# A change to a kernel

A Trainium2 kernel in raw Bass. Each change is traced through the code before it is run; then its result is given, and at the end why.

## The inputs

The reference program's inputs, by name, type and shape:

~~~text
L0_attn_x: float32 [8, 512, 128]
L0_attn_wq_w: float32 [128, 128]
L0_attn_wq_b: float32 [128]
L0_attn_wk_w: float32 [128, 128]
L0_attn_wk_b: float32 [128]
L0_attn_wv_w: float32 [128, 128]
L0_attn_wv_b: float32 [128]
L0_ffn_weight: float32 [128, 128]
L0_ffn_bias: float32 [128]
L0_ffn_delta_w: float32 [128, 4]
L0_ffn_delta_act: float32 [1]
~~~

## The kernel

This version passes the check below. Parts that the changes do not touch are left out, as marked.

~~~python
from contextlib import ExitStack
import numpy as np
import concourse.bass as bass
from concourse import mybir
F32 = mybir.dt.float32
BF16 = mybir.dt.bfloat16
U32 = mybir.dt.uint32
ALU = mybir.AluOpType
ACT = mybir.ActivationFunctionType
AX = mybir.AxisListType
B, S, D, H = 8, 512, 128, 16
HD = D // H
P = 128
T = S // P
# ... lines 15 to 18 left out
PARTS = 3
PROD = PARTS * PARTS * HD
SROWS = 96
MROWS = SROWS + PARTS
VW = 32
BLK = 32
NB = D // BLK
BANKS = 3
# ... lines 27 to 32 left out
BETA = 4.0
RANGE = 0.5
LN2 = float(np.log(2.0))
EXPO = 0x7F800000
# ... lines 37 to 50 stand in the diff
OUT = dict(copy=2, turn=4, add=6)
def macaron_kernel(nc, x, wq, bq, wk, bk, wv, bv, w, bias, delta_w, delta_act, ident_in, rope_in, out):
    xv = x.rearrange("b (t p) d -> b p t d", p=P)
    ov = out.rearrange("b (t p) d -> p b t d", p=P)
    scratch_q = nc.dram_tensor("parts_q", [2, PARTS, HD, H, S], BF16).ap()
    scratch_k = nc.dram_tensor("parts_k", [2, HD, PARTS, H, S], BF16).ap()
    with ExitStack() as ctx:
        def sb(name, shape, dt=F32):
            return ctx.enter_context(nc.sbuf_tensor(name, shape, dt))
        def sem(name):
            return ctx.enter_context(nc.semaphore(name))
        xres = sb("xres", [P, B * T * D])
        ident = sb("ident", [P, P])
# ... lines 64 to 74 stand in the diff
        biasp = sb("biasp", [PARTS, PARTS, 2 * D], BF16)
        ones3 = sb("ones3", [PARTS, P], BF16)
        wtmp = sb("wtmp", [P, 4, D])
        wtiny = sb("wtiny", [P, 8, NB])
# ... lines 79 to 84 left out
        feat = {n: [sb(f"feat_{n}{i}", [P, H, S], BF16) for i in range(2)] for n in "qk"}
        vfeat = [sb(f"vfeat{i}", [P, T, H, VW]) for i in range(2)]
        probs = sb("probs", [P, US, 2 * S])
        outT = sb("outT", [P, S])
        recip = sb("recip", [P, T, UH])
        onorm = sb("onorm", [P, T, UH, HD])
        negmax = sb("negmax", [P, G, UH * T])
# ... lines 92 to 98 stand in the diff
        qkparts = [sb(f"qkparts_{n}", [P, PARTS, S], BF16) for n in "qk"]
        def norm_buffers(n):
            return dict(stats=sb(f"stats_{n}", [P, T, 6]), mv=sb(f"mv_{n}", [P, T, 2]), ve=sb(f"ve_{n}", [P, T]),
                        rstd=sb(f"rstd_{n}", [P, T]), nm=sb(f"nm_{n}", [P, T]), nb=sb(f"nb_{n}", [P, T]),
                        xn=sb(f"xn_{n}", [P, T * D]))
        def ffn_buffers(n):
            return norm_buffers(n) | dict(
                amax=sb(f"amax_{n}", [P, 5, T * NB]), xs=sb(f"xs_{n}", [P, T * D]), xc=sb(f"xc_{n}", [P, T * D]),
                p2=sb(f"p2_{n}", [P, T * D]), magic=sb(f"magic_{n}", [P, T * D]), xq=sb(f"xq_{n}", [P, T * D], BF16),
                xqT=sb(f"xqT_{n}", [P, S], BF16))
        bufs = {"f1": ffn_buffers("f1"), "f2": ffn_buffers("f2"), "pj": norm_buffers("pj")}
        st = ctx.enter_context(nc.psum_tensor("st", [P, BANKS, S], F32))
        sc = ctx.enter_context(nc.psum_tensor("sc", [P, BANKS, S], F32))
        ot = ctx.enter_context(nc.psum_tensor("ot", [P, S], F32))
        misc = ctx.enter_context(nc.psum_tensor("misc", [P, S], F32))
        miscb = misc[:, :].bitcast(BF16)
        x_loaded = [sem(f"x_loaded{b}") for b in range(B)]
        w_loaded = sem("w_loaded")
        bias_loaded = sem("bias_loaded")
        consts_loaded = sem("consts_loaded")
        init_vec = sem("init_vec")
        init_ones = sem("init_ones")
        init_act = sem("init_act")
        init_pe = sem("init_pe")
# ... lines 123 to 132 left out
        x_attended = sem("x_attended")
        max_split = sem("max_split")
        max_turned = sem("max_turned")
        max_rows = sem("max_rows")
# ... lines 137 to 147 stand in the diff
        qk_low = sem("qk_low")
        parts_out = sem("parts_out")
        feat_loaded = [sem(f"feat_loaded{g}") for g in range(G)]
        stored = sem("stored")
        LN = {n: dict(stats=sem(f"{n}_stats"),
                      rstd=sem(f"{n}_rstd"),
                      norm=sem(f"{n}_norm")) for n in ("f1", "f2", "pj")}
        FF = {n: dict(scale=sem(f"{n}_scale"),
                      scaled=sem(f"{n}_scaled"),
                      expo=sem(f"{n}_expo"),
                      quant=sem(f"{n}_quant"),
                      turned=sem(f"{n}_turned"),
                      xqT=sem(f"{n}_xqT"),
                      mul=sem(f"{n}_mul"),
# ... lines 162 to 168 stand in the diff
            return isinstance(b, int)
        def has(b):
            return not known(b) or 0 <= b < B
        def after(value):
            return not known(value) or value > 0
        def bank(j):
            return j % BANKS if j < 2 * STEPS - 1 else 1
        def back(j):
            return next(n for n in range(1, 2 * BANKS) if bank((j - n) % (2 * STEPS)) == bank(j))
        def hurried(n, b):
# ... lines 179 to 185 stand in the diff
        def xb(b, lo=0, n=T * D):
            if known(b):
                return xres[:, b * T * D + lo:b * T * D + lo + n]
            return xres[:, bass.ds(b * (T * D) + lo, n)]
# ... lines 190 to 197 left out
        def turns(b, par, s, n, key, first, i=None, later=0):
            table = dict(f1=FFN1, f2=FFN2, pj=PROJ)[n]
            step = (table[key] if i is None else table[key][i]) + later
            out = [(nb, npar) for nb, npar in turns_of_batch(b, par, s, step, first) if not known(nb) or (n, nb) not in FIRST]
            for (name, nb), own in FIRST.items():
                if known(b) and name == n:
                    step = (own[key] if i is None else own[key][i]) + later
                    out += [turn for turn in turns_of_batch(b, par, s, step, first) if turn[0] == nb]
            return out
# ... lines 207 to 216 left out
                slot(b, b % 2)
        block = ctx.enter_context(nc.Block())
        @block.sync
        def _(sp):
# ... lines 221 to 244 stand in the diff
                        sp.wait_ge(feat_loaded[g], FEATS * b)
                for a in range(PARTS):
                    for i in range(2):
                        if a == 0:
                            sp.wait_ge(qk_high, 2 * b + i + 1)
                        if a == 1:
                            sp.wait_ge(qk_mid, 2 * b + i + 1)
                        if a == 2:
                            sp.wait_ge(qk_low, 2 * b + i + 1)
                        dst = scratch_q[par, a] if i == 0 else scratch_k[par, :, a]
                        sp.dma_start(dst.rearrange("d h s -> h d s"), qkparts[i][:, a, :]).then_inc(parts_out, 16)
            def load_features(b, par, half):
                if half == 0:
                    if known(b) and b < 2:
                        sp.wait_ge(init_act, ACT_STEPS - 1 + b)
                if after(32 * b):
                    sp.wait_ge(max_loaded[half], 32 * b)
                if half == 0:
                    sp.wait_ge(parts_out, 96 * (b + 1))
                for g in (2 * half, 2 * half + 1):
# ... lines 265 to 267 left out
                    for c in range(PARTS):
                        sp.dma_start(feat["q"][par][c:PROD:PARTS, heads, :].rearrange("r h s -> r (h s)"),
                                     q).then_inc(feat_loaded[g], 16)
                        sp.dma_start(feat["k"][par][PARTS * HD * c:PARTS * HD * (c + 1), heads, :]
                                     .rearrange("r h s -> r (h s)"), k).then_inc(feat_loaded[g], 16)
            def store(b):
                sp.wait_ge(FF["f2"]["added"], b + 1)
                dst = ov[:, b] if known(b) else ov[:, bass.ds(b, 1)].rearrange("p o t d -> p (o t) d")
# ... lines 276 to 281 stand in the diff
                        for nb, npar in turns(b, par, s, "pj", "load", 2, i=half):
                            load_features(nb, npar, half)
                    for nb, npar in turns_of_batch(b, par, s, FFN2["store"], -1):
                        store(nb)
            slots(sp, slot)
            sp.wait_ge(stored, 16 * B)
        @block.gpsimd
        def _(pool):
# ... lines 290 to 306 left out
            def set_up():
                pool.wait_ge(bias_loaded, BIASES)
                link(nc.gpsimd.tensor_scalar(biasin[:, D:2 * D], biasin[:, D:2 * D], 0.5, None, ALU.mult))
                c = slice(0, 2 * D)
# ... lines 311 to 314 left out
                link(nc.gpsimd.tensor_scalar(biasr[:, 1, c], biasp[:, 0, c], ident[0:PARTS, 0:1], None, ALU.mult))
                link(nc.gpsimd.tensor_scalar(biasr[:, 0, c], biasp[:, 1, c], ident[0:PARTS, 1:2], None, ALU.mult))
                link(nc.gpsimd.tensor_tensor(biasr[:, 0, c], biasr[:, 0, c], biasr[:, 1, c], ALU.add))
                link(nc.gpsimd.tensor_scalar(biasr[:, 1, c], biasp[:, 2, c], ident[0:PARTS, 2:3], None, ALU.mult))
                link(nc.gpsimd.tensor_tensor(bias3[:, c], biasr[:, 0, c], biasr[:, 1, c], ALU.add))
                assert done[0] == BIAS_STEP
            def rstd(n, b):
                k, s = bufs[n], LN[n]
                pool.wait_ge(s["stats"], 3 * b + 3)
                if after(b):
                    pool.wait_ge(s["norm"], b)
                nc.gpsimd.tensor_tensor(k["rstd"][:, :], k["ve"][:, :], nhalf[:, :], ALU.pow).then_inc(s["rstd"], 1)
                pool.wait_ge(s["rstd"], 2 * b + 1)
                nc.gpsimd.tensor_tensor(k["nb"][:, :], k["nm"][:, :], k["rstd"][:, :], ALU.mult).then_inc(s["rstd"], 1)
            def blocks(ap):
                return ap.rearrange("p (n k) -> p n k", k=BLK)
            def per_block(ap):
                return ap.unsqueeze(2).broadcast_to([P, T * NB, BLK])
            def scale(n, b):
                k, s = bufs[n], FF[n]
                pool.wait_ge(s["scale"], 5 * b + 5)
                if after(b):
                    pool.wait_ge(s["expo"], b)
                if after(4 * b):
                    pool.wait_ge(s["quant"], 4 * b)
                nc.gpsimd.tensor_tensor(blocks(k["xs"][:, :]), blocks(k["xn"][:, :]), per_block(k["amax"][:, 4, :]),
                                        ALU.mult).then_inc(s["scaled"], 1)
            def quant(n, b):
                k, s = bufs[n], FF[n]
                pool.wait_ge(s["quant"], 4 * b + 1)
                nc.gpsimd.tensor_tensor(k["xs"][:, :], k["xc"][:, :], k["magic"][:, :], ALU.add).then_inc(s["quant"], 1)
# ... lines 346 to 348 left out
                if after(b):
                    pool.wait_ge(s["turned"], b)
                nc.gpsimd.tensor_tensor(blocks(k["xq"][:, :]), blocks(k["p2"][:, :]), per_block(k["amax"][:, 3, :]),
                                        ALU.mult).then_inc(s["quant"], 1)
            def split_max(b, g):
                u = G * b + g
                pool.wait_ge(sc_maxed, 16 * u + 16)
                if after(u):
                    pool.wait_ge(max_turned, u)
                src = negmax[:, g, :]
                gate(pool)
                nc.gpsimd.tensor_scalar(maxparts[:, 0, :], src, 1.0, None, ALU.mult).then_inc(max_split, 1)
                pool.wait_ge(max_split, 4 * u + 1)
                nc.gpsimd.tensor_tensor(maxrest[:, :], src, maxparts[:, 0, :], ALU.subtract).then_inc(max_split, 1)
                pool.wait_ge(max_split, 4 * u + 2)
                gate(pool)
                nc.gpsimd.tensor_scalar(maxparts[:, 1, :], maxrest[:, :], 1.0, None, ALU.mult).then_inc(max_split, 1)
                pool.wait_ge(max_split, 4 * u + 3)
                nc.gpsimd.tensor_tensor(maxparts[:, 2, :], maxrest[:, :], maxparts[:, 1, :], ALU.subtract).then_inc(max_split, 1)
            def rotate(b, j):
# ... lines 369 to 380 stand in the diff
                    pool.wait_ge(qk_low, 2 * (b - 1) + i + 1)
                nc.gpsimd.tensor_tensor(qkrest[i][:, :], qkT[i][:, :], qkparts[i][:, 0, :], ALU.subtract).then_inc(qk_rest, 1)
            def low(b, i):
                pool.wait_ge(qk_mid, 2 * b + i + 1)
                if after(96 * b):
                    pool.wait_ge(parts_out, 96 * b)
                nc.gpsimd.tensor_tensor(qkparts[i][:, 2, :], qkrest[i][:, :], qkparts[i][:, 1, :], ALU.subtract).then_inc(qk_low, 1)
            def attended(b, g):
# ... lines 389 to 392 left out
                nc.gpsimd.tensor_tensor(cols, cols, onorm[:, :, :, :].rearrange("p t h d -> p t (h d)"),
                                        ALU.add).then_inc(x_attended, 1)
            def slot(b, par):
                for s in range(STEPS):
                    for nb, _, g in turns_of_unit(b, par, s, MAX["split"], 1):
                        split_max(nb, g)
                    for nb, _, g in turns_of_unit(b, par, s, OUT["add"], -1):
                        if not hurried("f2", nb) or g < G - 1:
                            attended(nb, g)
                    for n, first in (("f2", -1), ("f1", 2), ("pj", 2)):
                        for nb, _ in turns(b, par, s, n, "rstd", first):
                            rstd(n, nb)
                    if known(b) and b == -2 and s == FFN1["rstd"]:
                        set_up()
                    for n, first in (("f2", -1), ("f1", 2)):
                        for nb, _ in turns(b, par, s, n, "scale", first):
                            if not hurried(n, nb):
                                scale(n, nb)
                        for nb, _ in turns(b, par, s, n, "quant", first):
                            if not hurried(n, nb):
                                quant(n, nb)
                    for j in range(4):
                        for nb, _ in turns(b, par, s, "pj", "rope", 2, i=j):
                            if not hurried("pj", nb):
                                rotate(nb, j)
                    for i in range(2):
                        for nb, _ in turns(b, par, s, "pj", "rest", 2, i=i):
                            if not hurried("pj", nb):
                                rest(nb, i)
                        for nb, _ in turns(b, par, s, "pj", "low", 2, i=i):
                            if not hurried("pj", nb):
                                low(nb, i)
            slots(pool, slot)
        @block.scalar
        def _(act):
            def feature_rows(n, i, value):
                low, count = (SROWS, PARTS) if value else (64, SROWS - 64)
                nc.scalar.copy(feat[n][i][low:low + count, :, :].rearrange("r h s -> r (h s)").bitcast(F32),
                               zeroone[low:low + count, value:value + 1].broadcast_to([count, H * S // 2])).then_inc(init_act, 1)
            act.wait_ge(init_pool, 2)
            feature_rows("k", 0, 0)
            act.wait_ge(w_loaded, 3 * 16)
            nc.scalar.activation(wtiny[:, 7, :], delta[:, 0:NB], ACT.Tanh, scale=BETA).then_inc(init_act, 1)
            nc.scalar.activation(invf[:, :], delta[:, NB:NB + 1], ACT.Tanh, scale=BETA).then_inc(init_act, 1)
            act.wait_ge(init_act, 3)
            nc.scalar.activation(fscale[:, 0:NB], wtiny[:, 7, :], ACT.Exp, scale=RANGE * LN2).then_inc(init_act, 1)
            nc.scalar.activation(fscale[:, NB:NB + 1], invf[:, :], ACT.Exp, scale=RANGE * LN2).then_inc(init_act, 1)
            feature_rows("k", 1, 0)
            feature_rows("q", 1, 0)
            def set_up():
                act.wait_ge(bias_loaded, BIASES)
                act.wait_ge(consts_loaded, CONSTS)
                for i in range(2):
                    nc.scalar.copy(qkpre[:, i, :].rearrange("p (t h d) -> p t h d", t=T, d=HD),
# ... lines 447 to 453 stand in the diff
            def norm(n, b, half):
                k, s = bufs[n], LN[n]
                if half == 0:
                    act.wait_ge(s["rstd"], 2 * b + 2)
                    if n == "pj" and after(b):
                        act.wait_ge(xn_turned, b)
                    if n != "pj" and after(2 * b - 1):
                        act.wait_ge(FF[n]["scaled"], 2 * b - 1)
                    gate(act)
                for t in (2 * half, 2 * half + 1):
                    ins = nc.scalar.activation(k["xn"][:, t * D:(t + 1) * D], xb(b, t * D, D), ACT.Identity,
                                               bias=k["nb"][:, t:t + 1], scale=k["rstd"][:, t:t + 1])
                if half == 1:
                    ins.then_inc(s["norm"], 1)
            def copy_xqT(n, b):
                act.wait_ge(FF[n]["turned"], b + 1)
                if after(b):
                    act.wait_ge(FF[n]["mul"], b)
                nc.scalar.copy(bufs[n]["xqT"][:, :], miscb[:, 0:S]).then_inc(FF[n]["xqT"], 1)
            def copy_xnT(b):
                act.wait_ge(xn_turned, b + 1)
                if after(b):
# ... lines 476 to 483 stand in the diff
                if known(b) and b < 2:
                    act.wait_ge(init_pool, FILLS)
                if after(16 * (b - 1)):
                    act.wait_ge(pv_done, 16 * (b - 1))
# ... lines 488 to 494 stand in the diff
            def mid(b, i):
                act.wait_ge(qk_rest, 2 * b + i + 1)
                nc.scalar.copy(qkparts[i][:, 1, :], qkrest[i][:, :]).then_inc(qk_mid, 1)
            def copy_max(b, g):
                u = G * b + g
                act.wait_ge(max_turned, u + 1)
                if after(2 * b + g // 2):
                    act.wait_ge(max_loaded[g % 2], 16 * (2 * b + g // 2))
                n = PARTS * UH * T
                nc.scalar.copy(maxrows[:, g % 2, :], miscb[0:n, 0:P]).then_inc(max_rows, 1)
# ... lines 505 to 508 left out
            def copy_out(b, g):
                u = G * b + g
                act.wait_ge(pv_done, 4 * u + 4)
                if after(u):
                    act.wait_ge(ot_turned, u)
                nc.scalar.copy(outT[:, :], ot[:, :]).then_inc(ot_out, 1)
            def exp(b, s, j):
# ... lines 516 to 518 left out
                if j == 0 and after(4 * (u - 1) + 2 * half + 2):
                    act.wait_ge(pv_done, 4 * (u - 1) + 2 * half + 2)
                nc.scalar.activation(probs[:, s % US, j * S:(j + 1) * S], st[:, bank(2 * s + j), :], ACT.Exp,
                                     scale=SCALE).then_inc(exp_done, 1)
            def slot(b, par):
                for s in range(STEPS):
# ... lines 525 to 527 left out
                    for nb, _, g in turns_of_unit(b, par, s, MAX["copy"], 1):
                        copy_max(nb, g)
                    for nb, npar, g in turns_of_unit(b, par, s, MAX["load"], 1):
                        load_max_rows(nb, npar, g)
                    for nb, _, g in turns_of_unit(b, par, s, OUT["copy"], -1):
                        copy_out(nb, g)
                    for n, first in (("f2", -1), ("f1", 2), ("pj", 2)):
                        for half in range(2):
                            for nb, _ in turns(b, par, s, n, "norm", first, later=half):
                                if not hurried(n, nb):
                                    norm(n, nb, half)
                    if known(b) and b == -2 and s == FFN1["rstd"]:
                        set_up()
                    for n, first in (("f2", -1), ("f1", 2)):
                        for nb, _ in turns(b, par, s, n, "turn", first):
                            copy_xqT(n, nb)
                            if known(nb) and (n, nb) == ("f1", 0):
                                feature_rows("q", 0, 0)
                                feature_rows("k", 0, 1)
                    for nb, _ in turns(b, par, s, "pj", "turn", 2):
# ... lines 548 to 557 stand in the diff
                        for nb, _ in turns(b, par, s, "pj", "high", 2, i=i):
                            high(nb, i)
                        for nb, _ in turns(b, par, s, "pj", "mid", 2, i=i):
                            mid(nb, i)
            slots(act, slot)
        @block.vector
        def _(dve):
            count = [0]
            def link(ins):
                count[0] += 1
                ins.then_inc(init_vec, 1)
                dve.wait_ge(init_vec, count[0])
# ... lines 570 to 576 stand in the diff
                def bc(ap):
                    return ap.unsqueeze(2).broadcast_to([P, NB, BLK])
                link(nc.vector.tensor_reduce(amax, wv4, AX.X, ALU.max, apply_absolute_value=True))
                link(nc.vector.tensor_scalar(amax, amax, TINY, None, ALU.max))
                link(nc.vector.tensor_scalar(floor2.bitcast(U32), amax.bitcast(U32), EXPO, None, ALU.bitwise_and))
                link(nc.vector.tensor_scalar(s0, floor2, 0.25, None, ALU.mult))
                dve.wait_ge(init_act, 5)
                link(nc.vector.tensor_tensor(scl, s0, fscale[:, 0:NB], ALU.mult))
                link(nc.vector.reciprocal(inv, scl))
                link(nc.vector.tensor_tensor(tmp(0), wv4, bc(inv), ALU.mult))
                link(nc.vector.tensor_scalar(tmp(1), tmp(0), FP4_MAX, -FP4_MAX, ALU.min, ALU.max))
                link(nc.vector.tensor_scalar(wtmp[:, 0, :].bitcast(U32), wtmp[:, 1, :].bitcast(U32), EXPO, None, ALU.bitwise_and))
                link(nc.vector.tensor_scalar(tmp(2), tmp(0), MAGIC, MAGIC, ALU.mult, ALU.max))
                link(nc.vector.tensor_tensor(tmp(3), tmp(1), tmp(2), ALU.add))
                link(nc.vector.tensor_tensor(tmp(1), tmp(3), tmp(2), ALU.subtract))
                link(nc.vector.tensor_tensor(tmp(0), tmp(1), bc(scl), ALU.mult))
                link(nc.vector.tensor_scalar(halff[:, :], fscale[:, NB:NB + 1], 0.5, None, ALU.mult))
                link(nc.vector.tensor_scalar(wtmp[:, 1, :], wtmp[:, 0, :], halff[:, 0:1], None, ALU.mult))
# ... lines 595 to 597 left out
            def set_up_parts():
                dve.wait_ge(init_pe, 3)
                wt = st[:, 2, 0:D]
# ... lines 601 to 605 left out
            def stats(n, b):
# ... lines 607 to 611 left out
                elif n == "pj":
# ... lines 613 to 615 left out
                if after(2 * b):
                    dve.wait_ge(s["rstd"], 2 * b)
                gate(dve)
                for t in range(T):
                    ins = nc.vector.bn_stats(k["stats"][:, t, :], xb(b, t * D, D))
                ins.then_inc(s["stats"], 1)
            def aggregate(n, b):
                k, s = bufs[n], LN[n]
                dve.wait_ge(s["stats"], 3 * b + 1)
                gate(dve)
                for t in range(T):
                    ins = nc.vector.bn_aggr(k["mv"][:, t, :], k["stats"][:, t, :])
                ins.then_inc(s["stats"], 1)
                dve.wait_ge(s["stats"], 3 * b + 2)
                nc.vector.tensor_scalar(k["ve"][:, :], k["mv"][:, :, 1], EPS, None, ALU.add)
                nc.vector.tensor_scalar(k["nm"][:, :], k["mv"][:, :, 0], -1.0, None, ALU.mult).then_inc(s["stats"], 1)
            def block_scales(n, b, step):
                k, s = bufs[n], FF[n]
                m, a = k["amax"], 5 * b
                if step == 0:
                    dve.wait_ge(LN[n]["norm"], b + 1)
# ... lines 637 to 644 left out
                elif step == 2:
                    dve.wait_ge(s["scale"], a + 2)
                    nc.vector.tensor_scalar(m[:, 3, :], m[:, 1, :], TINY_FLOOR, 0.25, ALU.max, ALU.mult).then_inc(s["scale"], 1)
# ... lines 648 to 650 left out
                else:
                    dve.wait_ge(s["scale"], a + 4)
                    nc.vector.tensor_scalar(m[:, 4, :], m[:, 2, :], invf[:, 0:1], None, ALU.mult).then_inc(s["scale"], 1)
            def blocks(ap):
                return ap.rearrange("p (n k) -> p n k", k=BLK)
            def per_block(ap):
                return ap.unsqueeze(2).broadcast_to([P, T * NB, BLK])
            def norm(n, b):
                k, s = bufs[n], LN[n]
                dve.wait_ge(s["rstd"], 2 * b + 2)
                if n != "pj" and b > 0:
                    dve.wait_ge(FF[n]["scaled"], 2 * b - 1)
                for t in range(T):
                    ins = nc.vector.tensor_scalar(k["xn"][:, t * D:(t + 1) * D], xb(b, t * D, D), k["rstd"][:, t:t + 1],
                                                  k["nb"][:, t:t + 1], ALU.mult, ALU.add)
                ins.then_inc(s["norm"], 1)
            def scale(n, b):
                k, s = bufs[n], FF[n]
                dve.wait_ge(s["scale"], 5 * b + 5)
                if after(4 * b):
                    dve.wait_ge(s["quant"], 4 * b)
                nc.vector.tensor_tensor(blocks(k["xs"][:, :]), blocks(k["xn"][:, :]), per_block(k["amax"][:, 4, :]),
                                        ALU.mult).then_inc(s["scaled"], 1)
            def quant(n, b):
                k, s = bufs[n], FF[n]
                dve.wait_ge(s["quant"], 4 * b + 1)
                nc.vector.tensor_tensor(k["xs"][:, :], k["xc"][:, :], k["magic"][:, :], ALU.add).then_inc(s["quant"], 1)
# ... lines 678 to 680 left out
                if after(b):
                    dve.wait_ge(s["turned"], b)
                nc.vector.tensor_tensor(blocks(k["xq"][:, :]), blocks(k["p2"][:, :]), per_block(k["amax"][:, 3, :]),
                                        ALU.mult).then_inc(s["quant"], 1)
            def exponents(n, b, step):
                k, s = bufs[n], FF[n]
                if step == 0:
                    dve.wait_ge(s["scaled"], 2 * b + 1)
                    if after(4 * b):
# ... lines 690 to 696 left out
                else:
                    dve.wait_ge(s["expo"], b + 1)
                    nc.vector.tensor_scalar(k["magic"][:, :], k["p2"][:, :], MAGIC, MAGIC, ALU.mult,
                                            ALU.max).then_inc(s["quant"], 1)
            def add_ffn(n, b):
                dve.wait_ge(FF[n]["mul"], b + 1)
# ... lines 703 to 716 stand in the diff
                    dve.wait_ge(qk_low, 2 * (b - 1) + i + 1)
                nc.vector.tensor_tensor(qkrest[i][:, :], qkT[i][:, :], qkparts[i][:, 0, :], ALU.subtract).then_inc(qk_rest, 1)
            def low(b, i):
                dve.wait_ge(qk_mid, 2 * b + i + 1)
                if after(96 * b):
                    dve.wait_ge(parts_out, 96 * b)
                nc.vector.tensor_tensor(qkparts[i][:, 2, :], qkrest[i][:, :], qkparts[i][:, 1, :], ALU.subtract).then_inc(qk_low, 1)
            def maxima(b, g, j):
                n = 64 * b + 16 * g + j
                dve.wait_ge(sc_ready, n + 1)
                if j == 0 and after(4 * (G * b + g - 3)):
                    dve.wait_ge(max_split, 4 * (G * b + g - 3))
                nc.vector.tensor_reduce(negmax[:, g, j:j + 1], sc[:, bank(16 * g + j), :], AX.X, ALU.max,
                                        negate=True).then_inc(sc_maxed, 1)
            def invert_sums(b, g):
                u = G * b + g
                o = misc[:, :].rearrange("p (t h v) -> p t h v", t=T, v=VW)
                dve.wait_ge(ot_turned, u + 1)
                nc.vector.reciprocal(recip[:, :, :], o[:, :, :, HD]).then_inc(ot_recip, 1)
            def normalise(b, g):
                u = G * b + g
                o = misc[:, :].rearrange("p (t h v) -> p t h v", t=T, v=VW)
                dve.wait_ge(ot_recip, u + 1)
                if after(u):
                    dve.wait_ge(x_attended, u)
                nc.vector.tensor_tensor(onorm[:, :, :, :], o[:, :, :, 0:HD],
                                        recip[:, :, :].unsqueeze(3).broadcast_to([P, T, UH, HD]), ALU.mult
                                        ).then_inc(o_normed, 1)
            def attended(b, g):
# ... lines 746 to 749 left out
                nc.vector.tensor_tensor(cols, cols, onorm[:, :, :, :].rearrange("p t h d -> p t (h d)"),
                                        ALU.add).then_inc(x_attended, 1)
            def slot(b, par):
                for s in range(STEPS):
                    mb, _, mg, ms = ahead(b, par, s)
                    for nb, _, g in turns_of_unit(b, par, s, OUT["turn"] + 1, -1):
                        invert_sums(nb, g)
                    for n, first in (("f2", -1), ("f1", 2)):
                        for nb, _ in turns(b, par, s, n, "mul", first, later=1):
# ... lines 759 to 761 left out
                    for nb, _, g in turns_of_unit(b, par, s, OUT["turn"] + 1, -1):
                        normalise(nb, g)
                        if hurried("f2", nb) and g == G - 1:
                            attended(nb, g)
                    for n, first in (("f2", -1), ("f1", 2), ("pj", 2)):
                        for nb, _ in turns(b, par, s, n, "stats", first):
                            stats(n, nb)
                        for nb, _ in turns(b, par, s, n, "stats", first, later=1):
                            aggregate(n, nb)
                    if known(b) and b == -2 and s == FFN1["rstd"]:
                        set_up()
                    for n, first in (("f2", -1), ("f1", 2), ("pj", 2)):
                        for nb, _ in turns(b, par, s, n, "norm", first):
                            if hurried(n, nb):
                                norm(n, nb)
                    for n, first in (("f2", -1), ("f1", 2)):
                        for nb, _ in turns(b, par, s, n, "amax", first):
                            block_scales(n, nb, 0)
                            if hurried(n, nb):
                                for step in range(1, 5):
                                    block_scales(n, nb, step)
                        for later in (1, 2):
                            for nb, _ in turns(b, par, s, n, "amax", first, later=later):
                                if not hurried(n, nb):
                                    block_scales(n, nb, 2 * later)
                        for nb, _ in turns(b, par, s, n, "scale", first):
                            if hurried(n, nb):
                                scale(n, nb)
                        for nb, _ in turns(b, par, s, n, "expo", first):
                            exponents(n, nb, 0)
                            if hurried(n, nb):
                                exponents(n, nb, 1)
                                exponents(n, nb, 2)
                        for nb, _ in turns(b, par, s, n, "expo", first, later=1):
                            if not hurried(n, nb):
                                exponents(n, nb, 2)
                        for nb, _ in turns(b, par, s, n, "quant", first):
                            if hurried(n, nb):
# ... lines 800 to 802 left out
                    for j in range(4):
                        for nb, _ in turns(b, par, s, "pj", "rope", 2, i=j):
                            if hurried("pj", nb):
                                rotate(nb, j)
                    for i in range(2):
                        for nb, _ in turns(b, par, s, "pj", "rest", 2, i=i):
                            if hurried("pj", nb):
                                rest(nb, i)
                        for nb, _ in turns(b, par, s, "pj", "low", 2, i=i):
                            if hurried("pj", nb):
                                low(nb, i)
                    if has(mb):
                        maxima(mb, mg, 2 * ms + 1)
                    for n, first in (("f2", -1), ("f1", 2)):
                        for later in (0, 1):
                            for nb, _ in turns(b, par, s, n, "amax", first, later=later):
                                if not hurried(n, nb):
                                    block_scales(n, nb, 2 * later + 1)
                        for nb, _ in turns(b, par, s, n, "expo", first):
                            if not hurried(n, nb):
                                exponents(n, nb, 1)
            slots(dve, slot)
        @block.tensor
# ... lines 826 to 834 stand in the diff
                    ins = nc.tensor.transpose(st[:, i, t * P:(t + 1) * P], qkpre[:, i, t * P:(t + 1) * P], ident[:, :])
            ins.then_inc(init_pe, 1)
            pe.wait_ge(init_vec, WQ_STEP)
            nc.tensor.transpose(st[:, 2, 0:D], wtmp[:, 1, :], ident[:, :]).then_inc(init_pe, 1)
            pe.wait_ge(init_act, 12)
            last = [None]
            def misc_free(then):
                if last[0] is not None:
                    reader, value = last[0]
                    pe.wait_ge(reader, value)
                last[0] = then
            def turn_xq(n, b):
                pe.wait_ge(FF[n]["quant"], 4 * b + 4)
                misc_free((FF[n]["xqT"], b + 1))
                for t in range(T):
                    ins = nc.tensor.transpose(miscb[:, t * P:(t + 1) * P], bufs[n]["xq"][:, t * D:(t + 1) * D], identb[:, :])
                ins.then_inc(FF[n]["turned"], 1)
            def mul_w(n, b):
# ... lines 853 to 857 left out
                misc_free((FF[n]["added"], b + 1))
                nc.tensor.matmul(misc[:, :], ones3[:, :], bias3[:, D:2 * D].unsqueeze(1).broadcast_to([PARTS, T, D]),
                                 start=True, stop=False)
                for t in range(T):
                    o = misc[:, t * D:(t + 1) * D]
# ... lines 863 to 866 left out
            def turn_xn(b):
                pe.wait_ge(LN["pj"]["norm"], b + 1)
                misc_free((xnT_ready, b + 1))
                for t in range(T):
                    ins = nc.tensor.transpose(misc[:, t * P:(t + 1) * P], bufs["pj"]["xn"][:, t * D:(t + 1) * D], ident[:, :])
                ins.then_inc(xn_turned, 1)
            def project(b, j):
# ... lines 874 to 880 stand in the diff
                nc.tensor.matmul(misc[:, :], ones3[:, :], bias3[:, 0:D].unsqueeze(1).broadcast_to([PARTS, T, D]),
                                 start=True, stop=False)
                for t in range(T):
                    ins = nc.tensor.matmul(misc[:, t * D:(t + 1) * D], xnT[:, t * P:(t + 1) * P], wvT[:, :], start=False, stop=t == T - 1)
                ins.then_inc(v_done, 1)
            def turn_max(b, g):
# ... lines 887 to 889 left out
                misc_free((max_rows, u + 1))
# ... lines 891 to 893 left out
            def turn_out(b, g):
                u = G * b + g
                pe.wait_ge(ot_out, u + 1)
                misc_free((o_normed, u + 1))
                for t in range(T):
                    ins = nc.tensor.transpose(misc[:, t * P:(t + 1) * P], outT[:, t * P:(t + 1) * P], ident[:, :])
                ins.then_inc(ot_turned, 1)
            def scoresT(b, par, s, j):
# ... lines 902 to 905 left out
                if after(n + 1 - back(2 * s + j)):
# ... lines 907 to 909 left out
            def scores(b, par, g, j):
# ... lines 911 to 914 left out
                if after(n + 1 - back(16 * g + j)):
                    pe.wait_ge(sc_maxed, n + 1 - back(16 * g + j))
                nc.tensor.matmul(sc[:, bank(16 * g + j), :], feat["q"][par][0:SROWS, h, t * P:(t + 1) * P],
                                 feat["k"][par][0:SROWS, h, :], start=True, stop=True).then_inc(sc_ready, 1)
            def times_v(b, par, g, kb):
                u = G * b + g
                if kb == 0:
                    if after(u):
# ... lines 923 to 925 left out
                pe.wait_ge(exp_done, 2 * (US * u + UH * (kb // 2 + 1)))
                for i in range(UH):
                    ins = nc.tensor.matmul(ot[VW * i:VW * (i + 1), :], vfeat[par][:, kb, UH * g + i, :],
                                           probs[:, UH * (kb // 2) + i, S * (kb % 2):S * (kb % 2 + 1)],
# ... lines 930 to 936 stand in the diff
                    last[0] = before
                for s in range(STEPS):
                    mb, mpar, mg, ms = ahead(b, par, s)
                    if s % 2 == 1:
# ... lines 941 to 951 left out
                    for nb, _, g in turns_of_unit(b, par, s, MAX["turn"], 1):
                        turn_max(nb, g)
                    for nb, _, g in turns_of_unit(b, par, s, OUT["turn"], -1):
                        turn_out(nb, g)
                    for n, first in (("f2", -1), ("f1", 2)):
                        for nb, _ in turns(b, par, s, n, "turn", first):
                            turn_xq(n, nb)
                        for nb, _ in turns(b, par, s, n, "mul", first):
# ... lines 960 to 966 stand in the diff
                        project_v(nb)
            slots(pe, slot)
WQ_STEP, VEC_STEPS = 15, 20
FILLS, BIAS_STEP = 7, 17
TABLES, ACT_STEPS = 14, 17
_INS = ['L0_attn_x', 'L0_attn_wq_w', 'L0_attn_wq_b', 'L0_attn_wk_w', 'L0_attn_wk_b', 'L0_attn_wv_w', 'L0_attn_wv_b',
        'L0_ffn_weight', 'L0_ffn_bias', 'L0_ffn_delta_w', 'L0_ffn_delta_act']
def _rope_table():
    i = np.arange(HD // 2, dtype=np.float32)
    theta = np.power(np.float32(10000.0), np.float32(-2.0) * i / np.float32(HD)).astype(np.float32)
    ang = np.outer(np.arange(S, dtype=np.float32), theta).astype(np.float32)
# ... lines 978 to 980 left out
def kernel(**inputs):
# ... lines 982 to 987 left out
    given = [(n, inputs[n]) for n in _INS] + [("identity", _np.eye(P, dtype=_np.float32)), ("rope", _rope_table())]
# ... lines 989 to 992 left out
    args.append(nc.dram_tensor("out_0_dram", (B, S, D), F32, kind="ExternalOutput").ap())
# ... lines 994 to 996 left out
~~~

## The check

Each version is built for the chip and then run in the instruction-level simulator with its race detector on. The run must end, and the outputs must be finite and agree with the reference within bounds. A version can fail by a data race, a semaphore race, a deadlock, NaN or inf, wrong values, a read of memory that it has not written, or a refusal by the build. The simulator fills memory that was never written with NaN and refuses most reads of bytes that still belong to an earlier tile.

## Change 1, to the kernel above

~~~diff
--- before.py
+++ after.py
@@ -37,14 +37,14 @@
 TWO_ONES = float(np.array(0x3F803F80, np.uint32).view(np.float32))
 MAGIC = 0.5 * 1.5 * 2.0 ** 23
 FFN1 = dict(stats=3, rstd=4, norm=6, amax=8, scale=10, expo=11, quant=11, turn=15, mul=16)
-PROJ = dict(stats=20, rstd=21, norm=23, turn=25, qk=(27, 29, 31, 32), rope=(28, 30, 33, 34), high=(32, 37),
+PROJ = dict(stats=20, rstd=21, norm=23, turn=25, qk=(27, 30), swap=(28, 31), rope=(28, 30, 33, 34), high=(32, 37),
             rest=(35, 38), mid=(36, 39), low=(38, 40), write=40, load=(44, 52), v=35)
 FFN2 = dict(stats=7, rstd=9, norm=11, amax=13, scale=16, expo=16, quant=19, turn=22, mul=23, store=29)
 FIRST = {
-    ("pj", 0): dict(PROJ, qk=(27, 27, 27, 27), rope=(28, 28, 29, 30), high=(28, 30), rest=(29, 31), mid=(29, 31), low=(30, 32), v=31,
-                    write=33, load=(34, 35)),
+    ("pj", 0): dict(PROJ, qk=(27, 27), swap=(27, 28), rope=(28, 29, 28, 30), high=(29, 30), rest=(30, 30), mid=(31, 31),
+                    low=(31, 31), v=30, write=33, load=(34, 35)),
     ("f1", 1): dict(FFN1, stats=-17, rstd=-15, norm=-12, amax=-6, scale=-3, expo=1, quant=1, turn=5, mul=6),
-    ("pj", 1): dict(PROJ, stats=11, rstd=12, norm=13, turn=19, qk=(20, 21, 22, 23), rope=(21, 23, 26, 27), high=(25, 29),
+    ("pj", 1): dict(PROJ, stats=11, rstd=12, norm=13, turn=19, qk=(20, 22), swap=(21, 23), rope=(21, 23, 26, 27), high=(25, 29),
                     rest=(28, 30), mid=(29, 31), low=(30, 32), v=24, write=33),
 }
 MAX = dict(split=1, turn=2, copy=2, load=3)
@@ -64,11 +64,11 @@
         identb = sb("identb", [P, P], BF16)
         rope = sb("rope", [P, T, 2, HD])
         ropeT = sb("ropeT", [P, 2, S])
-        wload = sb("wload", [P, 6, D])
-        wqkT = sb("wqkT", [P, 4 * D])
+        wload = sb("wload", [P, 4, D])
+        wqkT = sb("wqkT", [P, 2 * D])
         wvT = sb("wvT", [P, D])
         w3 = sb("w3", [P, PARTS, D], BF16)
-        biascol = sb("biascol", [P, 4])
+        biascol = sb("biascol", [P, 2])
         biasin = sb("biasin", [PARTS, 2 * D])
         bias3 = sb("bias3", [PARTS, 2 * D], BF16)
         biasr = sb("biasr", [PARTS, 2, 2 * D])
@@ -92,7 +92,8 @@
         maxrest = sb("maxrest", [P, UH * T])
         maxparts = sb("maxparts", [P, PARTS, UH * T], BF16)
         maxrows = sb("maxrows", [PARTS * UH * T, 2, P], BF16)
-        qkpre = sb("qkpre", [P, 4, S])
+        qkpre = sb("qkpre", [P, 2, S])
+        qkswap = sb("qkswap", [P, 2, S])
         xnT = sb("xnT", [P, S])
         qkT = [sb(f"qkT_{n}", [P, S]) for n in "qk"]
         qkrest = [sb(f"qkrest_{n}", [P, S]) for n in "qk"]
@@ -137,11 +138,12 @@
         max_loaded = [sem(f"max_loaded{i}") for i in range(2)]
         v_ready = sem("v_ready")
         qk_pre = sem("qk_pre")
+        qk_swapped = [sem(f"qk_swapped_{n}") for n in "qk"]
         xn_turned = sem("xn_turned")
         xnT_ready = sem("xnT_ready")
         qk_done = sem("qk_done")
         v_done = sem("v_done")
-        rope_step = sem("rope_step")
+        rope_step = [sem(f"rope_step_{n}") for n in "qk"]
         qk_high = sem("qk_high")
         qk_rest = sem("qk_rest")
         qk_mid = sem("qk_mid")
@@ -162,7 +164,7 @@
                       added=sem(f"{n}_added")) for n in ("f1", "f2")}
         gates = {e.engine: sem(f"gate_{n}") for n, e in
                  (("pe", nc.tensor), ("act", nc.scalar), ("dve", nc.vector), ("pool", nc.gpsimd))}
-        CONSTS = 14 * 16
+        CONSTS = 6 * 16
         BIASES = 3 * 16
         FEATS = 2 * PARTS * 16
         def known(b):
@@ -179,7 +181,7 @@
             return known(b) and (n, b) in (("f1", 0), ("pj", 0), ("f2", B - 1))
         def qk_bank(b, j):
             if known(b) and b == 0:
-                return sc[:, j, :] if j < BANKS else ot[:, :]
+                return sc[:, j, :]
             return misc[:, :]
         def gate(eng):
             eng.sem_inc(gates[eng.engine], 1)
@@ -221,24 +223,22 @@
             sp.dma_start(xres[:, 0:T * D].rearrange("p (t d) -> p t d", t=T), xv[0]).then_inc(x_loaded[0], 16)
             sp.dma_start(delta[:, 0:NB], delta_w).then_inc(w_loaded, 16)
             sp.dma_start(delta[:, NB:NB + 1], delta_act.partition_broadcast(P)).then_inc(w_loaded, 16)
-            sp.dma_start(wload[:, 5, :], w).then_inc(w_loaded, 16)
+            sp.dma_start(wload[:, 3, :], w).then_inc(w_loaded, 16)
             sp.dma_start(ident[:, :], ident_in).then_inc(bias_loaded, 16)
             for i, src in enumerate((bv, bias)):
                 sp.dma_start(biasin[:, i * D:(i + 1) * D], src.partition_broadcast(PARTS)).then_inc(bias_loaded, 16)
             sp.dma_start(rope[:, :, :, :], rope_in).then_inc(consts_loaded, 16)
-            for src, i in ((wq, 0), (wk, 2)):
+            for i, src in enumerate((wq, wk, wv)):
                 sp.dma_start(wload[:, i, :], src).then_inc(consts_loaded, 16)
-                for e in range(2):
-                    sp.dma_start(wload[e:P:2, i + 1, :], src[1 - e:P:2, :]).then_inc(consts_loaded, 16)
-            sp.dma_start(wload[:, 4, :], wv).then_inc(consts_loaded, 16)
-            for src, i in ((bq, 0), (bk, 2)):
+            for i, src in enumerate((bq, bk)):
                 sp.dma_start(biascol[:, i:i + 1], src.unsqueeze(1)).then_inc(consts_loaded, 16)
-                pairs = src.rearrange("(i e o) -> i e o", e=2, o=1)
-                for e in range(2):
-                    sp.dma_start(biascol[e:P:2, i + 1:i + 2], pairs[:, 1 - e, :], allow_slow_non_contiguous=True).then_inc(consts_loaded, 16)
             for b in range(1, B):
                 sp.dma_start(xres[:, b * T * D:(b + 1) * T * D].rearrange("p (t d) -> p t d", t=T),
                              xv[b]).then_inc(x_loaded[b], 16)
+            def swap_pairs(b, i):
+                sp.wait_ge(qk_pre, 2 * b + i + 1)
+                for e in range(2):
+                    sp.dma_start(qkswap[e:P:2, i, :], qkpre[1 - e:P:2, i, :]).then_inc(qk_swapped[i], 16)
             def write_parts(b, par):
                 if after(FEATS * b):
                     for g in range(G):
@@ -276,6 +276,9 @@
                 sp.dma_start(dst, xb(b).rearrange("p (t d) -> p t d", t=T)).then_inc(stored, 16)
             def slot(b, par):
                 for s in range(STEPS):
+                    for i in range(2):
+                        for nb, _ in turns(b, par, s, "pj", "swap", 2, i=i):
+                            swap_pairs(nb, i)
                     for nb, npar in turns(b, par, s, "pj", "write", 2):
                         write_parts(nb, npar)
                     for half in range(2):
@@ -369,12 +372,15 @@
                 i, swapped = j // 2, j % 2
                 if known(b) and b == 1 and j == 0:
                     pool.wait_ge(init_act, TABLES)
-                pool.wait_ge(qk_pre, 4 * (b - 1) + j + 1)
-                nc.gpsimd.tensor_tensor(qkpre[:, j, :], qkpre[:, j, :], ropeT[:, swapped, :], ALU.mult).then_inc(rope_step, 1)
-                if swapped:
-                    pool.wait_ge(rope_step, 6 * b + 3 * i + 2)
+                if not swapped:
+                    pool.wait_ge(qk_pre, 2 * b + i + 1)
                     pool.wait_ge(qk_rest, 2 * (b - 1) + i + 1)
-                    nc.gpsimd.tensor_tensor(qkT[i][:, :], qkpre[:, j - 1, :], qkpre[:, j, :], ALU.add).then_inc(rope_step, 1)
+                    nc.gpsimd.tensor_tensor(qkT[i][:, :], qkpre[:, i, :], ropeT[:, 0, :], ALU.mult).then_inc(rope_step[i], 1)
+                else:
+                    pool.wait_ge(qk_swapped[i], 32 * (b + 1))
+                    nc.gpsimd.tensor_tensor(qkswap[:, i, :], qkswap[:, i, :], ropeT[:, 1, :], ALU.mult).then_inc(rope_step[i], 1)
+                    pool.wait_ge(rope_step[i], 3 * b + 2)
+                    nc.gpsimd.tensor_tensor(qkT[i][:, :], qkT[i][:, :], qkswap[:, i, :], ALU.add).then_inc(rope_step[i], 1)
             def rest(b, i):
                 pool.wait_ge(qk_high, 2 * b + i + 1)
                 if after(2 * (b - 1) + i + 1):
@@ -447,7 +453,7 @@
                                    rope[:, :, i, :].unsqueeze(2).broadcast_to([P, T, H, HD])).then_inc(init_act, 1)
                 nc.scalar.copy(identb[:, :], ident[:, :]).then_inc(init_act, 1)
                 act.wait_ge(init_pe, 2)
-                nc.scalar.copy(wqkT[:, :], misc[:, :]).then_inc(init_act, 1)
+                nc.scalar.copy(wqkT[:, :], misc[:, 0:2 * D]).then_inc(init_act, 1)
                 nc.scalar.copy(wvT[:, :], ot[:, 0:D]).then_inc(init_act, 1)
                 for i in range(2):
                     nc.scalar.copy(ropeT[:, i, :], st[:, i, :]).then_inc(init_act, 1)
@@ -476,8 +482,9 @@
                     act.wait_ge(v_done, b)
                 nc.scalar.copy(xnT[:, :], misc[:, :]).then_inc(xnT_ready, 1)
             def copy_qk(b, j):
-                act.wait_ge(qk_done, 4 * b + j + 1)
-                act.wait_ge(rope_step, 6 * (b - 1) + 3 * (j // 2 + 1))
+                act.wait_ge(qk_done, 2 * b + j + 1)
+                if after(b):
+                    act.wait_ge(rope_step[j], 3 * b)
                 nc.scalar.activation(qkpre[:, j, :], qk_bank(b, j), ACT.Identity, bias=biascol[:, j:j + 1]).then_inc(qk_pre, 1)
             def copy_v(b, par):
                 act.wait_ge(v_done, b + 1)
@@ -488,7 +495,7 @@
                 nc.scalar.copy(vfeat[par][:, :, :, 0:HD], misc[:, :].rearrange("p (t h d) -> p t h d", t=T, d=HD)
                                ).then_inc(v_ready, 1)
             def high(b, i):
-                act.wait_ge(rope_step, 6 * b + 3 * i + 3)
+                act.wait_ge(rope_step[i], 3 * b + 3)
                 if after(96 * b):
                     act.wait_ge(parts_out, 96 * b)
                 nc.scalar.copy(qkparts[i][:, 0, :], qkT[i][:, :]).then_inc(qk_high, 1)
@@ -548,10 +555,9 @@
                         copy_xnT(nb)
                         if known(nb) and nb == 0:
                             feature_rows("k", 1, 1)
-                    for j in range(4):
+                    for j in range(2):
                         for nb, _ in turns(b, par, s, "pj", "qk", 2, i=j):
-                            if not hurried("pj", nb):
-                                copy_qk(nb, j)
+                            copy_qk(nb, j)
                     for nb, npar in turns(b, par, s, "pj", "v", 2):
                         copy_v(nb, npar)
                     for i in range(2):
@@ -570,7 +576,7 @@
             nc.vector.memset(ones3[:, :], 1.0).then_inc(init_ones, 1)
             def set_up():
                 dve.wait_ge(w_loaded, 3 * 16)
-                wv4 = wload[:, 5, :].rearrange("p (n k) -> p n k", k=BLK)
+                wv4 = wload[:, 3, :].rearrange("p (n k) -> p n k", k=BLK)
                 amax, floor2, s0, scl, inv = (wtiny[:, i, :] for i in range(5))
                 def tmp(i):
                     return wtmp[:, i, :].rearrange("p (n k) -> p n k", k=BLK)
@@ -703,14 +709,14 @@
                 nc.vector.tensor_tensor(xb(b), xb(b), misc[:, :], ALU.add).then_inc(FF[n]["added"], 1)
             def rotate(b, j):
                 i, swapped = j // 2, j % 2
-                dve.wait_ge(qk_done, 4 * b + j + 1)
-                if j == 0:
-                    dve.wait_ge(init_act, TABLES)
-                nc.vector.scalar_tensor_tensor(out=qkpre[:, j, :], in0=qk_bank(b, j), scalar=biascol[:, j:j + 1],
-                                               in1=ropeT[:, swapped, :], op0=ALU.add, op1=ALU.mult).then_inc(rope_step, 1)
-                if swapped:
-                    dve.wait_ge(rope_step, 6 * b + 3 * i + 2)
-                    nc.vector.tensor_tensor(qkT[i][:, :], qkpre[:, j - 1, :], qkpre[:, j, :], ALU.add).then_inc(rope_step, 1)
+                if not swapped:
+                    dve.wait_ge(qk_pre, 2 * b + i + 1)
+                    nc.vector.tensor_tensor(qkT[i][:, :], qkpre[:, i, :], ropeT[:, 0, :], ALU.mult).then_inc(rope_step[i], 1)
+                else:
+                    dve.wait_ge(qk_swapped[i], 32 * (b + 1))
+                    nc.vector.tensor_tensor(qkswap[:, i, :], qkswap[:, i, :], ropeT[:, 1, :], ALU.mult).then_inc(rope_step[i], 1)
+                    dve.wait_ge(rope_step[i], 3 * b + 2)
+                    nc.vector.tensor_tensor(qkT[i][:, :], qkT[i][:, :], qkswap[:, i, :], ALU.add).then_inc(rope_step[i], 1)
             def rest(b, i):
                 dve.wait_ge(qk_high, 2 * b + i + 1)
                 if after(2 * (b - 1) + i + 1):
@@ -826,9 +832,9 @@
         def _(pe):
             pe.wait_ge(bias_loaded, BIASES)
             pe.wait_ge(consts_loaded, CONSTS)
-            for i in range(4):
+            for i in range(2):
                 nc.tensor.transpose(misc[:, i * D:(i + 1) * D], wload[:, i, :], ident[:, :])
-            nc.tensor.transpose(ot[:, 0:D], wload[:, 4, :], ident[:, :]).then_inc(init_pe, 1)
+            nc.tensor.transpose(ot[:, 0:D], wload[:, 2, :], ident[:, :]).then_inc(init_pe, 1)
             pe.wait_ge(init_act, 9)
             for i in range(2):
                 for t in range(T):
@@ -874,7 +880,7 @@
                 if j == 0:
                     pe.wait_ge(xnT_ready, b + 1)
                 if not (known(b) and b == 0):
-                    misc_free((qk_pre, 4 * (b - 1) + j + 1))
+                    misc_free((qk_pre, 2 * b + j + 1))
                 nc.tensor.matmul(qk_bank(b, j), wqkT[:, j * D:(j + 1) * D], xnT[:, :], start=True, stop=True).then_inc(qk_done, 1)
             def project_v(b):
                 misc_free((v_ready, b + 1))
@@ -930,7 +936,7 @@
                                            start=kb == 0, stop=kb == T - 1)
                 ins.then_inc(pv_done, 1)
             def slot(b, par):
-                before = (qk_pre, 4 * b + 3)
+                before = (qk_pre, 2 * b + 4)
                 if known(b) and b == 1:
                     assert last[0] == before, "the slot before is to end with the keys"
                 if not known(b) or b == 6:
@@ -960,7 +966,7 @@
                             mul_w(n, nb)
                     for nb, _ in turns(b, par, s, "pj", "turn", 2):
                         turn_xn(nb)
-                    for j in range(4):
+                    for j in range(2):
                         for nb, _ in turns(b, par, s, "pj", "qk", 2, i=j):
                             project(nb, j)
                     for nb, _ in turns(b, par, s, "pj", "v", 2):
~~~

### Trace

1. The diff, in order.
   - Step tables: `PROJ` and its two `FIRST` entries get two-element `qk`, a new `swap`, and a new order of rope steps for batch 0.
   - Buffers: `wload` 6→4 columns of D, `wqkT` 4D→2D, `biascol` 4→2, `qkpre` 4→2 rows of S; new `qkswap` [P,2,S].
   - Semaphores: new `qk_swapped[2]`; `rope_step` becomes a list of two; `CONSTS` 14·16→6·16.
   - `qk_bank`: batch 0 uses `sc` banks 0 and 1 only, never `ot`.
   - sync: weight index 3, fewer constant loads, new `swap_pairs`.
   - gpsimd and vector `rotate`: the swapped half now comes from `qkswap`, and the sum builds up in `qkT`.
   - scalar: `wqkT` copy, `copy_qk` waits, `high` wait; `copy_qk` now also runs for batch 0.
   - tensor: two weight transposes, `misc_free` values, `before`, two `project` calls.

2. Constant loads. `consts_loaded` gets rope 1, weights 3, bias 2: six increments of 16 = 96 = `CONSTS`. The PE transposes `wload` 0 and 1 into `misc`, columns 0..255, and index 2 (wv) into `ot`. `misc[:, 0:2 * D]` fills `wqkT` exactly. `w` goes to index 3 and is read there as `wv4`. The count of `init_act` is unchanged: 1+2+2+2 = 7, then the set-up copies 8,9 / 10 / 11 / 12 / 13,14, so `TABLES` = 14 still names the second `ropeT` copy.

3. Arithmetic. The old code swapped weight rows and bias: row e of the pair took row 1-e. Now `qkswap[e:P:2, i, :]` takes `qkpre[1 - e:P:2, i, :]`, after the bias was added. Row 2m receives row 2m+1 and the reverse; pairs stay within a head because HD = 8 is even. `ropeT[:, 0]` multiplies the plain part and `ropeT[:, 1]` the swapped one, so the sum is the same. The two DMAs cover 64 partitions each, 128 together. The stride of two is in dim 0; the Trainium skill's DMA page takes a DMA's partitions from dim 0, and `feat["q"][par][c:PROD:PARTS, ...]` strides it the same way.

4. Does `qk_pre` count right? `copy_qk` now runs for every batch, two increments each. Batch 0 gives 1,2; batch 1 gives 3,4; batch 7 gives 15,16. Waiters use 2b+i+1: batch 0 i=1 waits 2, batch 3 i=0 waits 7, batch 7 i=1 waits 16. `qk_done` likewise. All increments of `qk_pre` come from ACT in FIFO order.

5. Does the `before` assert hold? 16 score tiles per group at two per step, with G = 4, give STEPS = 32. Slot 0 handles batch 2, whose keys are projected at step 30, leaving `(qk_pre, 2*2+1+1)` = 6. Slot 1 expects 2·1+4 = 6. Other `misc` users fall at 2,10,18,26 (maxima), 4,12,20,28 (outputs), 15,16 (`f1`), 22,23 (`f2`), 25 (`turn_xn`) and 27 (queries); v=35 lies in the next slot. Keys at 30 are last. For b=6, 16 = 2·7+2, the last value of batch 7.

6. Is `rope_step[i]` free of ambiguity? Per batch each index gets plain product, swapped product, sum. The sum waits 3b+2, which needs both products. For batch 0 the order on DVE is j=0 and j=2 at step 28, j=1 at 29, j=3 at 30; a single counter would have mixed them, the two counters do not. `high(0, i)` waits 3, `high(7, i)` waits 24. Batch 1 moves to Pool: its first increment follows `qk_rest >= i+1`, which follows `qk_high`, which follows `rope_step[i] >= 3`. The change of engine is ordered.

7. Can `qk_swapped[i]` be met by a wrong DMA? The wait is 32(b+1), both DMAs in full: 32, 64, ..., 256. The next batch's DMAs wait for `qk_pre`, whose `copy_qk` waits `rope_step[j] >= 3b`, and that count follows the consumer's wait. No later DMA fills an earlier count. The skill's warning about shared in-flight semaphores does not bite.

8. Overwrites. `qkpre[:, j]` for batch b is written after `rope_step[j] >= 3b`: the plain product has read it, and the swapped product waited for the DMAs that read it. `qkswap[:, i]` is rewritten by DMA only after the same chain, so the sum has read it. `qkT[i]` is now written earlier, at the plain product; Pool waits `qk_rest >= 2(b-1)+i+1`, and `rest` itself waited `qk_high`, so both readers are done. Batch 0 has no earlier writer. The initial rope staging in `qkpre` is read by PE transposes that ACT awaited through `init_pe >= 2`.

9. The removed `dve.wait_ge(init_act, TABLES)`: does DVE read `ropeT` unordered? It now waits `qk_pre`, incremented by an ACT instruction issued after the `ropeT` copies. The skill's PSUM page calls the ScalarE queue strict FIFO, and an engine-attached increment fires at completion. The kernel already rests on that elsewhere: `norm` increments only after its last activation, and `bn_stats` only at its last tile. The same chain covers `biascol`, since ACT waited `CONSTS` in `set_up`.

10. PSUM. Batch 0 writes `sc` 0 and 1, distinct banks, and ACT reads each after `qk_done`. Scores reuse `sc` only with features, which come through `high`, `parts_out` and the loads. Later batches use `misc` with `misc_free((qk_pre, 2b+j+1))`; the output transpose at 28 waits for the query copy, and the keys at 30 wait `o_normed`. `xnT` is rewritten after `v_done`, and v (30, 24, 35) follows the keys (27, 22, 30) each time.

11. Deadlock at the start? SP: swap(0,0) at 27 and swap(0,1) at 28 need `qk_pre` 1 and 2, which ACT gives at 27 after PE projects. DVE j=1 at 29 needs the first swap, and ACT `high(0,0)` at 29 follows. ACT at 30 runs `copy_v`, then `high(0,1)`; PE's v needs only `xnT_ready`. DVE runs j=3 before both `rest` calls. Step 31: `mid` precedes `low` across engines. The write is at 33.

12. Deadlock later? In a steady slot SP blocks at 28 and 31 on batch b+2, with a store at 29 and writes and loads at 8, 12, 20. `copy_qk` at 27 and 30 needs rotations of the previous batch, done around step 2 of that slot. No needed load lies behind a swap. Batch 1 swaps at 21 and 23, after its write-free start in slot -1.

13. Operands: elementwise fp32 in SBUF on Pool and DVE, in place with identical patterns, all starting at partition 0. Space shrinks: `qkpre` plus `qkswap` equal the old `qkpre`, and `wload` and `wqkT` lose columns.

14. Weighing: the riskiest new access is the partition-swapping DMA from `qkpre` into `qkswap`; `act.wait_ge(rope_step[j], 3 * b)` closes its reuse and `32 * (b + 1)` its arrival. Some lines are left out, but no printed line shows a fault. The forecast is that it passes.

Verdict before the run: it passes the check (chance of passing: 88 in 100).

### Result

The version passed the check. It also gave the right result on a Trainium2 chip.

## Why change 1 passed

A near version failed with a data race:

~~~text
RaceCondition: Single-core race (core 0)
READ(qkswap) without proper synchronization with prior op WRITE(qkswap) which is DVE instruction #80, but this READ is only synchronized with DVE instructions through #79.
Prior Instruction I-3763 : DVE TensorTensor wait:S[qk_swapped_q]>=32 out=[dt.float32@qkswap_set:[[1024, 128], [1, 512]]] in=[dt.float32@qkswap_set:[[1024, 128], [1, 512]], dt.float32@ropeT_set+512:[[1024, 128], [1, 512]]] op=AluOpType.mult  update:S[rope_step]++1
[cut]
~~~

From that version to this one (the hunks that bear on the fault; 2 others are left out):

~~~diff
--- before.py
+++ after.py
@@ -144,5 +144,5 @@
         qk_done = sem("qk_done")
         v_done = sem("v_done")
-        rope_step = sem("rope_step")
+        rope_step = [sem(f"rope_step_{n}") for n in "qk"]
         qk_high = sem("qk_high")
         qk_rest = sem("qk_rest")
@@ -496,5 +496,5 @@
                                ).then_inc(v_ready, 1)
             def high(b, i):
-                act.wait_ge(rope_step, 6 * b + 3 * i + 3)
+                act.wait_ge(rope_step[i], 3 * b + 3)
                 if after(96 * b):
                     act.wait_ge(parts_out, 96 * b)
@@ -712,10 +712,10 @@
                 if not swapped:
                     dve.wait_ge(qk_pre, 2 * b + i + 1)
-                    nc.vector.tensor_tensor(qkT[i][:, :], qkpre[:, i, :], ropeT[:, 0, :], ALU.mult).then_inc(rope_step, 1)
+                    nc.vector.tensor_tensor(qkT[i][:, :], qkpre[:, i, :], ropeT[:, 0, :], ALU.mult).then_inc(rope_step[i], 1)
                 else:
                     dve.wait_ge(qk_swapped[i], 32 * (b + 1))
-                    nc.vector.tensor_tensor(qkswap[:, i, :], qkswap[:, i, :], ropeT[:, 1, :], ALU.mult).then_inc(rope_step, 1)
-                    dve.wait_ge(rope_step, 6 * b + 3 * i + 2)
-                    nc.vector.tensor_tensor(qkT[i][:, :], qkT[i][:, :], qkswap[:, i, :], ALU.add).then_inc(rope_step, 1)
+                    nc.vector.tensor_tensor(qkswap[:, i, :], qkswap[:, i, :], ropeT[:, 1, :], ALU.mult).then_inc(rope_step[i], 1)
+                    dve.wait_ge(rope_step[i], 3 * b + 2)
+                    nc.vector.tensor_tensor(qkT[i][:, :], qkT[i][:, :], qkswap[:, i, :], ALU.add).then_inc(rope_step[i], 1)
             def rest(b, i):
                 dve.wait_ge(qk_high, 2 * b + i + 1)
~~~

The easiest place to break was batch 0's rotation on the Vector engine. Its table is `rope=(28, 29, 28, 30)`, so the order is j=0, j=2, j=1, j=3: both plain products precede the first swapped one.

With one `rope_step`, j=0 and j=2 raise it to 2. The swapped query product would make it 3, but `dve.wait_ge(rope_step, 6 * b + 3 * i + 2)` asks for 2, already met. The sum may then read `qkswap` before that product has landed.

The message fits: the prior write is the DVE TensorTensor with `wait:S[qk_swapped_q]>=32` and `update:S[rope_step]++1`, #80, while the read is synchronized only through #79. The reader is not printed; it is likely the sum into `qkT[0]`. By the same count, `high(0, 0)`'s wait for 3 would be met by the swapped product, before the sum.

Now `rope_step[0]` goes 1 (plain), 2 (swapped), 3 (sum), so `dve.wait_ge(rope_step[i], 3 * b + 2)` and `high`'s `3 * b + 3` each name the right instruction. Deciding rule: a Vector read after a Vector write needs a semaphore wait that cannot be met before that write has landed, or an explicit drain. The message shows the checker demands it; the Trainium skill's VectorE page measures stale same-engine reads. The near version on a chip: not run.

The trace in hindsight. The forecast was right. Step 6 decided it: it listed batch 0's order and said "a single counter would have mixed them", which is the near version's race. Steps 7 and 8 properly close arrival and reuse of `qkswap` and `qkpre`.

Step 12 is false in "its write-free start in slot -1". Batch 0's `write=33` falls at step 33 - 32 = 1 of that slot, and its loads at 2 and 3. They come before batch 1's swaps at 21 and 23, so the conclusion stands.

Steps 5, 11 and 12 rested partly on left-out slot helpers such as `turns_of_batch`; the pass settles the assert and the absence of a deadlock. The correct chip result supports the pair-swapping DMA of step 3.

To carry over. When one counter serves two interleaved chains, list its increments in the issue order that each schedule table gives, and check that every wait value can be reached only by the instruction it stands for.
